# A change to a kernel

A Trainium2 kernel in Tile for eight cores. Each change is traced through the code before it is run; then its result is given, and at the end why.

## The inputs

From the reference program:

~~~python
kernel_name = 'mk_metaformer_d1_conv_nhwc256_r2_f0bee3'
~~~

The reference program's inputs, by name, type and shape, before any split over the cores:

~~~text
x: bfloat16 [4, 56, 56, 128]
L0_conv_w_reduce: bfloat16 [128, 32]
L0_conv_gamma: bfloat16 [32]
L0_conv_beta: bfloat16 [32]
L0_conv_mean: bfloat16 [32]
L0_conv_var: bfloat16 [32]
L0_conv_w_span: bfloat16 [32, 784]
L0_conv_b_span: bfloat16 [784]
L0_ffn_gate_w: bfloat16 [128, 8]
L0_ffn_gate_b: bfloat16 [8]
L0_ffn_W1: bfloat16 [8, 128, 256]
L0_ffn_b1: bfloat16 [8, 256]
L0_ffn_W2: bfloat16 [8, 256, 128]
L0_ffn_b2: bfloat16 [8, 128]
~~~

## The kernel

This version passes the check below.

~~~python
import ml_dtypes
import numpy as np
import concourse.bass as bass
import concourse.tile as tile
from concourse import mybir
BF = mybir.dt.bfloat16
F32 = mybir.dt.float32
ALU = mybir.AluOpType
ACT = mybir.ActivationFunctionType
AX = mybir.AxisListType
def input_shard_spec():
    return {"x": (("core_a", "core_b"), None, None, None)}
def _consts():
    eye = np.eye(128, dtype=np.float32)
    sst = np.zeros((128, 4, 128), np.float32)
    for c in range(128):
        sst[c, c // 8 % 4, c] = 1.0
    one = np.ones((128, 1), np.float32)
    one[0:32] = 0
    one[64:96] = 0
    w8 = np.tile(np.arange(8, 0, -1, dtype=np.float32)[None, :], (128, 8))
    return np.concatenate([eye, sst.reshape(128, -1), w8, one], axis=1).astype(ml_dtypes.bfloat16)
class _Order:
    def __init__(self, slots):
        self.units, self.slots = [], dict(slots)
    def add(self, name, engs, deps, prio, emit, take=None, free=(), extra=0.0):
        self.units.append(dict(name=name, engs=engs, deps=list(deps), prio=prio, emit=emit, take=[take] if isinstance(take, tuple) else (take or []),
                               free=list(free), extra=extra))
    TICK = 3.413
    def pe_end(self, t, spec, commit=False):
        cols, slots, w = spec
        k = int(t / self.TICK)
        dur = cols / (2400.0 if self.seen.get(k - 1, 0) >= 3060 else 1200.0) + 0.02
        pos, e, b0 = self.pos, t + dur, self.b0
        into = 256 - pos % 256
        if slots >= into:
            x = max(t + dur * into / slots, b0 + 3.65)
            e, b0 = x + dur * (1 - into / slots), x
        if commit:
            self.pos, self.b0 = pos + slots, b0
            k = int(e / self.TICK)
            self.seen[k] = self.seen.get(k, 0) + w
        return e
    def run(self, first=None, pos=0):
        self.pos, self.b0, self.seen = pos, -5.0, {-1: 4000}
        end, free_at, back = {}, {}, {k: [0.0] * n for k, n in self.slots.items()}
        held, on = {}, {}
        todo = list(self.units)
        todo.sort(key=lambda u: u["prio"])
        free_at.update(first or {})
        while todo:
            best, kept = None, {}
            for u in todo:
                if any(d not in end for d in u["deps"]):
                    continue
                t0 = 0.0
                es = set(u["engs"])
                for d in u["deps"]:
                    t0 = max(t0, end[d] + (0.13 if es == {on[d]} else 0.2 if on[d] == "PE" else 0.13))
                need = [o for o in u["take"] if o[1] not in held]
                if need:
                    pool = need[0][0]
                    n = len(need) + kept.get(pool, 0)
                    if pool not in kept:
                        kept[pool] = len(need)
                    if len(back[pool]) < n:
                        continue
                    t0 = max(t0, sorted(back[pool])[n - 1] + 0.15)
                for e, dur in u["engs"].items():
                    t = max(t0, free_at.get(e, 0.0))
                    if e == "PE":
                        dur = self.pe_end(t, dur) - t
                    key = (round((t + (0.0 if len(u["engs"]) == 1 else dur - min(u["engs"].values()))) / 0.15), u["prio"], t)
                    if best is None or key < best[0]:
                        best = (key, t, dur, e, u)
            assert best is not None, [u["name"] for u in todo][:10]
            _, t, dur, e, u = best
            todo.remove(u)
            for pool, owner in u["take"]:
                if owner not in held:
                    back[pool].remove(min(back[pool]))
                    held[owner] = pool
            if e == "PE":
                self.pe_end(t, u["engs"][e], True)
            free_at[e] = t + dur
            end[u["name"]] = t + dur + u["extra"]
            on[u["name"]] = e
            for o in u["free"]:
                back[held[o]].append(t + dur)
            u["emit"](e)
def kernel(tc, ins, outs):
    nc = tc.nc
    out = outs[0]
    x = ins["x"]
    names = {k.replace("L0_conv_", "").replace("L0_ffn_", ""): v for k, v in ins.items()}
    pid = nc.partition_id()
    half = pid % 2
    cst_np = _consts()
    cst = nc.inline_tensor(cst_np)
    zer = nc.inline_tensor(np.zeros((1, 8960), ml_dtypes.bfloat16))
    CH = [(0, 4), (4, 4), (8, 4), (12, 2)]
    HALVES = [(0, 8), (8, 6)]
    V, G, A, T = nc.vector, nc.gpsimd, nc.scalar, nc.tensor
    with tc.sbuf_pool(name="const", bufs=1) as cp, tc.sbuf_pool(name="big", bufs=1) as bp, \
            tc.tile_pool(name="dram", bufs=1, space=bass.MemoryType.DRAM) as dp, \
            tc.sbuf_pool(name="wk", bufs=2) as wk, tc.sbuf_pool(name="wk3", bufs=2) as wk3, \
            tc.psum_pool(name="ps", bufs=8) as ps, \
            tc.manual_schedule(engines={mybir.EngineType.PE, mybir.EngineType.Activation, mybir.EngineType.DVE}):
        DW = (10, 8)
        D = [dp.tile([16, 9, w * 128], BF, name=f"D{h}") for h, w in enumerate(DW)]
        C = dp.tile([2, 8, 896], BF, name="C")
        xt = bp.tile([128, 14, 128], BF, name="xt")
        row0 = nc.snap(half * 28)
        hrow = nc.snap(28 - half * 4)
        ztop = [nc.snap(16 - half * 16), nc.snap(16 - half * 8)]
        zbot = [nc.snap(half * 16), nc.snap(half * 8 + 8)]
        xi = x[0]
        GR = [(0, 9), (9, 5)]
        cf = cp.tile([128, cst_np.shape[1]], BF, name="cf")
        eps = cp.tile([128, 2], F32, name="eps")
        V.memset(eps[:, 0:1], 1e-6)
        V.memset(eps[:, 1:2], 1e-3)
        dum = cp.tile([1, 2], F32, name="dum")
        G.dma_start(out=cf[:], in_=cst[:, :])
        def own(eng, g, dx):
            b0, n = GR[g]
            eng.dma_start(out=xt[dx:112:4, b0:b0 + n, :],
                          in_=xi[bass.ds(row0, 28), :, :].rearrange("r (bx dx) c -> r dx bx c", dx=4)[:, dx, b0:b0 + n, :])
        def halo(eng, dx):
            eng.dma_start(out=xt[112 + dx:128:4, :, :],
                          in_=xi[bass.ds(hrow, 4), :, :].rearrange("r (bx dx) c -> r dx bx c", dx=4)[:, dx, :, :])
        for dx in range(4):
            own((nc.sync, nc.scalar)[dx % 2], 0, dx)
        for dx, e in enumerate((nc.sync, nc.scalar, G, G)):
            halo(e, dx)
        A.activation(dum[:, 0:1], eps[0:1, 0:1], ACT.Sqrt)
        for dx, e in enumerate((nc.sync, nc.sync, G, G)):
            own(e, 1, dx)
        ident = cf[:, 0:128]
        sst = cf[:, 128:640].rearrange("p (q s) -> p q s", q=4)
        o_ = 640
        w8 = cf[:112, o_:o_ + 64].rearrange("p (b e) -> p b e", e=8)
        onec = cf[:, o_ + 64:o_ + 65]
        bnr = cp.tile([4, 128], BF, name="bnr")
        G.memset(bnr[:], 0.0)
        for i, k in enumerate(("gamma", "beta", "mean", "var")):
            G.dma_start(out=bnr[i:i + 1, 0:32], in_=names[k][:].rearrange("(o p) -> o p", o=1))
        wrs = cp.tile([128, 32], BF, name="wrs")
        G.dma_start(out=wrs[:], in_=names["w_reduce"][:, :])
        wsp = cp.tile([128, 784], BF, name="wsp")
        V.memset(wsp[:], 0.0)
        for t in (0, 64):
            (nc.sync, G)[t // 64].dma_start(out=wsp[t:t + 32, :], in_=names["w_span"][:, :])
            (nc.sync, G)[t // 64].dma_start(out=wsp[t + 32:t + 33, :], in_=names["b_span"][:].rearrange("(o f) -> o f", o=1))
        b1r = cp.tile([16, 128], BF, name="b1r")
        nc.sync.dma_start(out=b1r[:], in_=names["b1"][:, :].rearrange("e (a h) -> (e a) h", a=2))
        xn = bp.tile([128, 26, 128], BF, name="xn")
        G.memset(xn[:, 0, :], 0.0)
        G.memset(xn[:, 15, :], 0.0)
        G.memset(xn[96:128, 16:26, :].rearrange("p b c -> p (b c)").bitcast(F32), 0.0)
        wr = cp.tile([128, 128], BF, name="wr")
        G.memset(wr[:], 0.0)
        G.tensor_copy(bnr[:, 64:96], bnr[:, 0:32])
        G.tensor_copy(wr[:, 0:32], wrs[:])
        G.tensor_copy(wr[:, 64:96], wrs[:])
        wpad = cp.tile([128, 16, 176], BF, name="wpad")
        G.memset(wpad[:].rearrange("p a b -> p (a b)").bitcast(F32), 0.0)
        mh = cp.tile([128, 4], F32, name="mh")
        G.memset(mh[:], -0.5)
        XI = [bp.tile([128, 7, w, 128], BF, name=f"XI{h}", tag=f"XI{h}") for h, w in enumerate(DW)]
        for h, w in enumerate(DW):
            G.dma_start(out=XI[h][120:128].rearrange("p a b c -> p (a b c)"),
                        in_=zer[0:1, 0:7 * w * 128].broadcast_to([8, 7 * w * 128]))
        gw = cp.tile([128, 8], BF, name="gw")
        G.dma_start(out=gw[:], in_=names["gate_w"][:, :])
        gb = cp.tile([112, 8], BF, name="gb")
        G.dma_start(out=gb[:], in_=names["gate_b"][:].rearrange("(o e) -> o e", o=1).broadcast_to([112, 8]))
        b2 = cp.tile([8, 128], BF, name="b2")
        G.dma_start(out=b2[:], in_=names["b2"][:, :])
        st = [bp.tile([128, n, 6], F32, name=f"st{h}") for h, (_, n) in enumerate(GR)]
        mv = [bp.tile([128, n, 2], F32, name=f"mv{h}") for h, (_, n) in enumerate(GR)]
        rs = [bp.tile([128, n], F32, name=f"rs{h}") for h, (_, n) in enumerate(GR)]
        nb1 = [bp.tile([128, n], F32, name=f"nb1{h}") for h, (_, n) in enumerate(GR)]
        def stats(h, i):
            V.bn_stats(st[h][:, i, :], xt[:, GR[h][0] + i, :])
        def aggr(h):
            for i in range(GR[h][1]):
                V.bn_aggr(mv[h][:, i, :], st[h][:, i, :])
        def rstd(h):
            A.activation(rs[h][:], mv[h][:, :, 1], ACT.Sqrt, bias=eps[:, 0:1])
        def rstd2(h):
            V.reciprocal(rs[h][:], rs[h][:])
            V.scalar_tensor_tensor(nb1[h][:], mv[h][:, :, 0], -1.0, rs[h][:], ALU.mult, ALU.mult)
        def norm(h, i, e):
            s_, d_ = xt[:, GR[h][0] + i, :], xn[:, 1 + GR[h][0] + i, :]
            if e is A:
                A.activation(d_, s_, ACT.Identity, bias=nb1[h][:, i:i + 1], scale=rs[h][:, i:i + 1])
            else:
                e.tensor_scalar(d_, s_, mv[h][:, i, 0:1], rs[h][:, i:i + 1], ALU.subtract, ALU.mult)
        def windows(h, eng):
            w, n = DW[h], HALVES[h][1]
            cs = slice(8 * h, 8 * h + w)
            eng.dma_start(out=D[h][:, 1:8, :].rearrange("n r f -> r n f"),
                          in_=xn[0:112, cs, :].rearrange("p b c -> p (b c)"))
            for r, z in ((0, ztop), (8, zbot)):
                nc.sync.dma_start(out=D[h][:, r, :],
                                  in_=xn[112:128, bass.ds(z[h], w), :].rearrange("p b c -> p (b c)"))
            ln = (6 * w + n) * 128
            last = [None, None]
            for hp in range(10):
                q, sh = (hp + 1) % 4, (hp + 1) // 4
                src = D[h][:].rearrange("(q d) r f -> q d (r f)", d=4)[q]
                for sw in range(3):
                    off = (sh * w + sw) * 128
                    last[(hp * 3 + sw) % 2] = (nc.sync, G)[(hp * 3 + sw) % 2].dma_start(
                        out=XI[h][hp * 12 + 4 * sw:hp * 12 + 4 * sw + 4].rearrange("p a b c -> p (a b c)")[:, 0:ln],
                        in_=src[:, off:off + ln])
            return last[0].ins
        for i in range(9):
            stats(0, i)
        aggr(0)
        rstd(0)
        stats(1, 0)
        stats(1, 1)
        rstd2(0)
        tb = cp.tile([128, 2], F32, name="tb")
        bns = cp.tile([128, 2], F32, name="bns")
        dm = ps.tile([128, 512], F32, name="dm", tag="ps")
        def warm(dst, n, k=1):
            for _ in range(k):
                T.matmul(dst[:, 0:n], lhsT=ident, rhs=cf[:, 0:n])
        warm(dm, 512, 14)
        pbn = ps.tile([128, 4], BF, name="pbn", tag="ps")
        T.transpose(pbn[:], bnr[:], ident[0:4, 0:4])
        warm(dm, 512, 3)
        A.activation(tb[:, 0:1], pbn[:, 3:4], ACT.Sqrt, bias=eps[0:128, 1:2])
        for i in (0, 3, 6):
            norm(0, i, A)
        for i in (1, 2, 4, 5, 7, 8):
            norm(0, i, V)
        xi0 = windows(0, nc.sync)
        V.reciprocal(tb[:, 0:1], tb[:, 0:1])
        V.tensor_tensor(bns[:, 0:1], tb[:, 0:1], pbn[:, 0:1], ALU.mult)
        stats(1, 2)
        V.tensor_tensor(tb[:, 1:2], bns[:, 0:1], pbn[:, 2:3], ALU.mult)
        stats(1, 3)
        V.scalar_tensor_tensor(bns[:, 1:2], tb[:, 1:2], -1.0, pbn[:, 1:2], ALU.mult, ALU.add)
        V.tensor_tensor(bns[:, 1:2], bns[:, 1:2], onec[0:128, :], ALU.add)
        rall = [None, None]
        def rtr(hf):
            b0, nbx = HALVES[hf]
            pt = ps.tile([128, 8, 128], BF, name="pt", tag="ps")
            for i in range(nbx):
                T.transpose(pt[:, i, 0:112], xn[0:112, 1 + b0 + i, :], ident[0:112, 0:112])
            xnT = bp.tile([128, 8, 112], BF, name=f"xnT{hf}")
            V.tensor_copy(xnT[:, 0:nbx, :], pt[:, 0:nbx, 0:112])
            return xnT
        def rmm(hf, xnT, b):
            hw = HALVES[hf][1] // 2
            pr = ps.tile([128, 512], F32, name="pr", tag="ps")
            T.matmul(pr[:, 0:hw * 112], lhsT=wr[:], rhs=xnT[:, hw * b:hw * b + hw, :])
            return pr
        def rrelu(hf, pr, b):
            hw = HALVES[hf][1] // 2
            A.activation(rall[hf][:, :, hw * 7 * b:hw * 7 * (b + 1)].rearrange("p n k -> p k n"),
                         pr[:, 0:hw * 112].rearrange("p (k n) -> p k n", n=16),
                         ACT.Relu, bias=bns[:, 1:2], scale=bns[:, 0:1])
        rall = [bp.tile([128, 16, n * 7], BF, name=f"ra{h}") for h, (_, n) in enumerate(HALVES)]
        xnT0 = rtr(0)
        warm(dm, 512, 5)
        prs = [rmm(0, xnT0, b) for b in range(2)]
        warm(dm, 512, 5)
        stats(1, 4)
        aggr(1)
        rstd(1)
        for b in range(2):
            rrelu(0, prs[b], b)
        V.tensor_copy(
            wpad[:, :, 0:156].rearrange("p g (a b) -> p g a b", b=12)[:, :, 3:10, 4:11],
            wsp[:].rearrange("p (g i j) -> p g i j", i=7, j=7))
        rstd2(1)
        for i in range(5):
            norm(1, i, V)
        A.activation(dum[:, 1:2], dum[:, 0:1], ACT.Gelu)
        dmc = cp.tile([1, 1], F32, name="dmc")
        V.tensor_copy(dmc[:], dm[0:1, 0:1])
        windows(1, nc.sync)
        w1 = cp.tile([128, 8, 256], BF, name="w1")
        w2 = cp.tile([128, 8, 2, 128], BF, name="w2")
        with tc.issue_after(xi0):
            nc.sync.dma_start(out=w1[:], in_=names["W1"][:, :, :].rearrange("e c h -> c e h"))
            nc.sync.dma_start(out=w2[:], in_=names["W2"][:, :, :].rearrange("e (a h) c -> h e a c", a=2))
        fin = bp.tile([112, 14, 128], BF, name="fin")
        b1c = cp.tile([128, 16], F32, name="b1c")
        Bt = [bp.tile([128, n * 7, 256], BF, name=f"B{h}") for h, (_, n) in enumerate(HALVES)]
        S = _Order({"ps": 8})
        s = {}
        def b1prep(e):
            pb = ps.tile([128, 16], BF, name="pb", tag="ps")
            T.transpose(pb[:], b1r[:], ident[0:16, 0:16])
            V.tensor_copy(b1c[:], pb[:])
        def bgen(hf, prio):
            nblk = HALVES[hf][1] * 7
            for g in range(16):
                def mm(e, g=g):
                    pgs = [ps.tile([128, 512], F32, name="pg", tag="ps") for t in range(2)]
                    for t in range(2 - 2 * hf):
                        T.matmul(pgs[t][:, 0:112], lhsT=wpad[64 * t:64 * t + 64, g, 0:128],
                                 rhs=rall[hf][64 * t:64 * t + 64, :, :].rearrange("p n k -> p (n k)")[:, 0:112])
                    for i in range(8):
                        for t in range(2):
                            px = 8 * t + i
                            off = (3 - px // 4) * 12 + 3 - px % 4
                            T.matmul(pgs[t][:, 0:nblk * 8].rearrange("p (b s) -> p b s", s=8)[:, :, i],
                                     lhsT=wpad[64 * t:64 * t + 64, g, off:off + 128],
                                     rhs=rall[hf][64 * t:64 * t + 64, px, :])
                    s["pg", hf, g] = pgs
                def ev(e, g=g, t=0):
                    dst = Bt[hf][:, :, g * 16 + 8 * t:g * 16 + 8 * t + 8]
                    src = s["pg", hf, g][t][:, 0:nblk * 8].rearrange("p (n s) -> p n s", s=8)
                    if e == "ACT":
                        A.activation(dst, src, ACT.Copy)
                    else:
                        V.tensor_copy(dst, src)
                nm = f"bg{hf}.{g}"
                S.add(nm, {"PE": (8 * nblk + (0 if hf else 112), 32 + (0 if hf else 4), 450)}, [f"r{hf}"], prio, mm, take=[("ps", nm + "0"), ("ps", nm + "1")])
                c_ = nblk * 8
                for t in range(2):
                    S.add(f"be{hf}.{g}.{t}", {"ACT": c_ * 0.00083 + 0.06, "DVE": c_ * 0.00104 + 0.07}, [nm], prio,
                          (lambda ev, t: lambda e: ev(e, t=t))(ev, t), free=[nm + str(t)])
        def main(ci, prio):
            c0, nb = CH[ci]
            hf = 0 if c0 < HALVES[1][0] else 1
            cl = slice(c0 - HALVES[hf][0], c0 - HALVES[hf][0] + nb)
            def res(e):
                s["tp", ci] = ps.tile([128, 4, 128], F32, name="tp", tag="ps")
                T.matmul(s["tp", ci][:, 0:nb, :], lhsT=ident[0:112, :], rhs=xt[0:112, c0:c0 + nb, :], start=True, stop=True)
            bd = [f"XI{hf}"] + ([f"pm{ci - 1}.{CH[ci - 1][1] - 1}"] if ci else []) + [f"be{hf}.{g}.{t}" for g in range(16) for t in range(2)]
            S.add(f"res{ci}", {"PE": (512, 2, 512)}, bd, prio, res, take=("ps", f"tp{ci}"))
            def pmm(e, i):
                pm = s["pm", ci, i] = ps.tile([128, 7, 64], F32, name="pm", tag="ps")
                bl = c0 + i - HALVES[hf][0]
                for by in range(7):
                    for j in range(4):
                        T.matmul(pm[32 * j:32 * j + 32, by, :], lhsT=XI[hf][:, by, bl, 32 * j:32 * j + 32],
                                 rhs=Bt[hf][:, bl * 7 + by, 64 * j:64 * j + 64])
            def cp_(e, i):
                P = s["P", ci, i] = wk.tile([128, 4, 112], BF, name="P", bufs=4)
                o_, i_ = P[:].rearrange("c g (y p) -> c y g p", p=16), s["pm", ci, i][:].rearrange("c y (g p) -> c y g p", p=16)
                if e == "ACT":
                    A.activation(o_, i_, ACT.Copy)
                else:
                    V.tensor_copy(o_, i_)
            def ssum(e, i):
                for g in range(4):
                    T.matmul(s["tp", ci][0:112, i, :], lhsT=s["P", ci, i][:, g, :], rhs=sst[:, g, :],
                             start=False, stop=True, skip_group_check=True)
            at = lambda f, i: lambda e: f(e, i)
            for i in range(nb):
                S.add(f"pm{ci}.{i}", {"PE": (448, 56, 448)}, bd, prio, at(pmm, i), take=("ps", f"pm{ci}.{i}"))
                S.add(f"P{ci}.{i}", {"DVE": 0.54, "ACT": 0.46}, [f"pm{ci}.{i}"], prio, at(cp_, i), free=[f"pm{ci}.{i}"])
                S.add(f"S{ci}.{i}", {"PE": (512, 8, 512)}, [f"P{ci}.{i}", f"res{ci}"], prio, at(ssum, i))
        def ln2(ci, prio):
            c0, nb = CH[ci]
            u = lambda nm, shp, dt=F32: bp.tile(shp, dt, name=f"{nm}{ci}")
            hf, j0 = ci // 2, c0 - HALVES[ci // 2][0]
            if j0 == 0:
                s["xT", hf] = bp.tile([128, 8, 112], BF, name=f"xT{hf}")
            st2, mv2, rs2 = u("st2", [112, 4, 6]), u("mv2", [112, 4, 2]), u("rs2", [112, 4])
            xn2, xT = u("xn2", [112, 4, 128], BF), s["xT", hf][:, j0:j0 + nb]
            def sta(e):
                ts = s["tp", ci]
                for i in range(nb):
                    V.bn_stats(st2[:, i, :], ts[0:112, i, :])
                for i in range(nb):
                    V.bn_aggr(mv2[:, i, :], st2[:, i, :])
            def rst(e):
                G.tensor_scalar(rs2[:, 0:nb], mv2[:, 0:nb, 1], 1e-5, None, ALU.add)
                G.tensor_tensor(rs2[:, 0:nb], rs2[:, 0:nb], mh[0:112, 0:nb], ALU.pow)
            def nrm(e):
                for i in range(nb):
                    V.tensor_scalar(xn2[:, i, :], s["tp", ci][0:112, i, :], mv2[:, i, 0:1], rs2[:, i:i + 1], ALU.subtract, ALU.mult)
            def tr(e):
                p = s["px", ci] = ps.tile([128, 4, 112], BF, name="px_", tag="ps")
                for i in range(nb):
                    T.transpose(p[:, i, :], xn2[:, i, :], ident[0:112, 0:112])
            def cpy(e):
                if e == "ACT":
                    A.activation(xT[:, 0:nb, :], s["px", ci][:, 0:nb, :], ACT.Copy)
                else:
                    V.tensor_copy(xT[:, 0:nb, :], s["px", ci][:, 0:nb, :])
            S.add(f"st{ci}", {"DVE": 0.275 * nb + 0.13}, [f"S{ci}.{i}" for i in range(nb)], prio, sta)
            S.add(f"rs{ci}", {"Pool": 0.35 + 0.2 * nb}, [f"st{ci}"], prio, rst)
            S.add(f"nr{ci}", {"DVE": 0.32 * nb}, [f"rs{ci}"], prio, nrm)
            S.add(f"tr{ci}", {"PE": (128 * nb, 2 * nb, 112 * nb)}, [f"nr{ci}"], prio, tr, take=("ps", f"px{ci}"))
            S.add(f"xT{ci}", {"DVE": 0.08 * nb, "ACT": 0.1 * nb}, [f"tr{ci}"], prio, cpy, free=[f"px{ci}"])
        def gate(ci, prio):
            nb = HALVES[ci][1]
            cs = (2 * ci, 2 * ci + 1)
            sm_ = lambda nm, dt=F32: bp.tile([112, 8, 8], dt, name=f"{nm}{ci}")
            s4_ = lambda nm: bp.tile([112, 8], F32, name=f"{nm}{ci}")
            N = lambda t_: t_[:, 0:nb]
            bc = lambda t_: t_[:, 0:nb].unsqueeze(2).broadcast_to([112, nb, 8])
            lg, m1, d, t_, nu, de, E_, cw, cwb = (sm_(n_) if n_ != "m1" else s4_(n_) for n_ in
                                                  ("lg", "m1", "d", "t_", "nu", "de", "E_", "cw", "cwf"))
            cwb = sm_("cwb", BF)
            smm, rc, d2, m2 = s4_("smm"), s4_("rc"), sm_("d2"), s4_("m2")
            cwT = bp.tile([8, 8, 112], BF, name=f"cwT{ci}")
            xT = s["xT", ci]
            def pl(e):
                p = s["pl", ci] = ps.tile([112, 8, 8], F32, name="pl", tag="ps")
                for i in range(nb):
                    T.matmul(p[:, i, :], lhsT=xT[:, i, :], rhs=gw[:])
            tt = lambda o, i0, i1, op: lambda: V.tensor_tensor(N(o), N(i0), i1() if callable(i1) else N(i1), op)
            red = lambda o, i0, op: lambda: V.tensor_reduce(N(o), N(i0), AX.X, op)
            bct = lambda t_: lambda: bc(t_)
            d_ = 0.055 + nb * 0.01
            sca, mxa, oha, scb, mxb, ohb = sm_("sca"), s4_("mxa"), sm_("oha"), sm_("scb"), s4_("mxb"), sm_("ohb")
            chain = [
                ("lg", lambda: V.tensor_tensor(N(lg), N(s["pl", ci]), gb[:].unsqueeze(1).broadcast_to([112, nb, 8]), ALU.add), [f"pl{ci}"]),
                ("m1", red(m1, lg, ALU.max), ["lg"]),
                ("d", tt(d, lg, bct(m1), ALU.subtract), ["m1"]),
                ("sca", lambda: V.scalar_tensor_tensor(N(sca), N(d), 0.0, N(w8), ALU.is_ge, ALU.mult), ["d"]),
                ("mxa", red(mxa, sca, ALU.max), ["sca"]),
                ("oha", tt(oha, sca, bct(mxa), ALU.is_equal), ["mxa"]),
                ("d2", lambda: V.scalar_tensor_tensor(N(d2), N(oha), -1e30, N(d), ALU.mult, ALU.add), ["oha"]),
                ("m2", red(m2, d2, ALU.max), ["d2"]),
                ("d3", tt(d2, d2, bct(m2), ALU.subtract), ["m2"]),
                ("scb", lambda: V.scalar_tensor_tensor(N(scb), N(d2), 0.0, N(w8), ALU.is_ge, ALU.mult), ["d3"]),
                ("mxb", red(mxb, scb, ALU.max), ["scb"]),
                ("ohb", tt(ohb, scb, bct(mxb), ALU.is_equal), ["mxb"]),
                ("cw", tt(cw, oha, ohb, ALU.add), ["ohb"]),
                ("de", lambda: V.reciprocal(N(de), N(de)), ["nd"]),
                ("E", tt(E_, nu, de, ALU.mult), ["de"]),
                ("sm", red(smm, E_, ALU.add), ["E"]),
                ("rc", lambda: V.reciprocal(N(rc), N(smm)), ["sm"]),
                ("cx", tt(cw, cw, E_, ALU.mult), ["E", "cw"]),
                ("cn", tt(cwb, cw, bct(rc), ALU.mult), ["cx", "rc"]),
            ]
            def th(e):
                A.activation(N(t_), N(d), ACT.Tanh, scale=0.5)
            def nd(e):
                G.tensor_scalar(N(nu), N(t_), 1.0, None, ALU.add)
                G.tensor_scalar(N(de), N(t_), -1.0, 1.0, ALU.mult, ALU.add)
            def pc(e):
                p = s["pc", ci] = ps.tile([8, 8, 112], BF, name="pc", tag="ps")
                for i in range(nb):
                    T.transpose(p[:, i, :], cwb[:, i, :], ident[0:112, 0:112])
            def ct(e):
                V.tensor_copy(cwT[:, 0:nb, :], s["pc", ci][:, 0:nb, :])
                G.dma_start(out=C[ci, :, 0:nb * 112], in_=cwT[:, 0:nb, :].rearrange("e b p -> e (b p)"))
                cwc = s["cwc", ci] = bp.tile([128, 8, nb * 112], BF, name=f"cwc{ci}")
                for h in range(2):
                    G.dma_start(out=cwc[:, 4 * h:4 * h + 4, :],
                                in_=C[ci:ci + 1, 4 * h:4 * h + 4, 0:nb * 112].broadcast_to([128, 4, nb * 112]))
            def bb(e, k):
                for i in range(CH[k][1]):
                    T.matmul(s["tp", k][0:112, i, :], lhsT=cwT[:, CH[k][0] - HALVES[ci][0] + i, :], rhs=b2[:], start=False,
                             stop=True, skip_group_check=True)
            S.add(f"pl{ci}", {"PE": (16 * nb, 2 * nb, 8 * nb)}, [f"xT{k}" for k in cs], prio, pl, take=("ps", f"pl{ci}"))
            if True:
                runs = [chain[:3], chain[3:13], chain[13:]]
                chain = [(r[-1][0], (lambda r: lambda: [f() for _, f, _ in r])(r), dp, len(r)) for r, dp in
                         zip(runs, ([f"pl{ci}"], ["d"], ["nd", "cw"]))]
            else:
                chain = [c + (1,) for c in chain]
            for nm, fn, deps, n in chain:
                S.add(f"g{nm}{ci}", {"DVE": 0.45 if nm == "de" else n * (d_ + 0.13) - 0.13 + (0.35 if n == 6 else 0)},
                      [f"g{k}{ci}" if k != f"pl{ci}" else k for k in deps], prio,
                      (lambda fn: lambda e: fn())(fn), free=[f"pl{ci}"] if nm in ("lg", "d") and deps[0] == f"pl{ci}" else ())
            S.add(f"th{ci}", {"ACT": 0.14}, [f"gd{ci}"], 0, th)
            S.add(f"gnd{ci}", {"Pool": 0.6}, [f"th{ci}"], prio, nd)
            S.add(f"pc{ci}", {"PE": (16 * nb, 2 * nb, 8 * nb)}, [f"gcn{ci}"], prio, pc, take=("ps", f"pc{ci}"))
            S.add(f"ct{ci}", {"DVE": 0.5}, [f"pc{ci}"], prio, ct, free=[f"pc{ci}"])
            S.add(f"cwc{ci}", {"DMA": 0.1}, [f"ct{ci}"], prio, lambda e: None, extra=7.5)
            S.add(f"cwd{ci}", {"DMA": 0.1}, [f"cwc{ci}"], prio, lambda e: None, extra=2.5)
            for k in cs:
                S.add(f"bb{k}", {"PE": (128 * CH[k][1], 2 * CH[k][1], 8 * CH[k][1])}, [f"ct{ci}", f"nr{k}"], prio,
                      (lambda k: lambda e: bb(e, k))(k))
        def experts(ci, pe, py):
            c0, nb = CH[ci]
            n_ = nb * 112
            j0 = c0 - HALVES[ci // 2][0]
            seq = lambda nm, q, back: [nm % divmod(q - back, 8)] if q >= back else []
            for e_ in range(8):
                for a in range(2):
                    def w1m(e, e_=e_, a=a):
                        p = s["ph", ci, e_, a] = ps.tile([128, 448], F32, name="ph", tag="ps")
                        T.matmul(p[:, 0:n_], lhsT=w1[:, e_, a * 128:(a + 1) * 128], rhs=s["xT", ci // 2][:, j0:j0 + nb, :])
                    def gl(e, e_=e_, a=a):
                        if a == 0:
                            s["hs", ci, e_] = wk.tile([128, 2, 448], BF, name="hs", bufs=24)
                        A.activation(s["hs", ci, e_][:, a, 0:n_], s["ph", ci, e_, a][:, 0:n_], ACT.Gelu,
                                     bias=b1c[:, 2 * e_ + a:2 * e_ + a + 1])
                    S.add(f"ph{ci}.{e_}.{a}", {"PE": (n_, 2, n_)}, [f"xT{ci}"] + seq("gl%d.%d." + str(a), 8 * ci + e_, 1), pe + e_ * 0.001, w1m, take=("ps", f"ph{ci}.{e_}.{a}"))
                    S.add(f"gl{ci}.{e_}.{a}", {"ACT": n_ * 0.00104 + 0.05}, [f"ph{ci}.{e_}.{a}"] + ([f"gl{ci}.{e_}.0"] if a else [f"w2{ci - 3}.{e_}"] if ci > 2 else []), pe + e_ * 0.001, gl,
                          free=[f"ph{ci}.{e_}.{a}"])
                def ml(e, e_=e_):
                    hs = s["hs", ci, e_]
                    V.tensor_tensor(hs[:, :, 0:n_], hs[:, :, 0:n_],
                                    s["cwc", ci // 2][:, e_, j0 * 112:j0 * 112 + n_].unsqueeze(1).broadcast_to([128, 2, n_]), ALU.mult)
                def w2m(e, e_=e_):
                    for i in range(nb):
                        m = min(128, n_ - i * 112)
                        for a in range(2):
                            T.matmul(s["tp", ci][0:m, i, :], lhsT=s["hs", ci, e_][:, a, i * 112:i * 112 + m],
                                     rhs=w2[:, e_, a, :], start=False, stop=True, skip_group_check=True)
                S.add(f"ml{ci}.{e_}", {"DVE": n_ * 0.00104 + 0.07},
                      [f"gl{ci}.{e_}.0", f"gl{ci}.{e_}.1", f"cw{'cd'[e_ // 4]}{ci // 2}"], py + e_ * 0.001, ml)
                S.add(f"w2{ci}.{e_}", {"PE": (256 * nb, 4 * nb, 256 * nb)}, [f"ml{ci}.{e_}", f"bb{ci}"], py + e_ * 0.001, w2m)
            def fn(e):
                bs = slice(c0, c0 + nb)
                if e == "ACT":
                    A.activation(fin[:, bs, :], s["tp", ci][0:112, 0:nb, :], ACT.Copy)
                else:
                    V.tensor_copy(fin[:, bs, :], s["tp", ci][0:112, 0:nb, :])
            S.add(f"fn{ci}", {"DVE": 0.14 * nb + 0.07, "ACT": 0.107 * nb + 0.06}, [f"w2{ci}.{e_}" for e_ in range(8)], py, fn, free=[f"tp{ci}"])
        S.add("r0", {"nil": 0.0}, [], 0, lambda e: None)
        bgen(0, 1)
        S.add("b1", {"PE": (16, 2, 2)}, ["be0.15.0"], 2, b1prep)
        def r1t(e):
            pt = s["pt"] = ps.tile([128, 8, 128], BF, name="pt", tag="ps")
            for i in range(6):
                T.transpose(pt[:, i, 0:112], xn[0:112, 9 + i, :], ident[0:112, 0:112])
        def r1c(e):
            s["xnT1"] = bp.tile([128, 8, 112], BF, name="xnT1")
            V.tensor_copy(s["xnT1"][:, 0:6, :], s["pt"][:, 0:6, 0:112])
        def r1m(e, b=0):
            s["pr", b] = rmm(1, s["xnT1"], b)
        S.add("r1t", {"PE": (700, 12, 600)}, ["be0.2.0"], 1.5, r1t, take=("ps", "pt"))
        S.add("r1c", {"DVE": 0.45}, ["r1t"], 1, r1c, free=["pt"])
        for b in range(2):
            S.add(f"r1m{b}", {"PE": (336, 2, 336)}, ["r1c"], 1, (lambda b: lambda e: r1m(e, b))(b), take=("ps", f"pr{b}"))
            S.add(f"r1{b}", {"ACT": 0.55}, [f"r1m{b}"], 1, (lambda b: lambda e: rrelu(1, s["pr", b], b))(b), free=[f"pr{b}"])
        S.add("r1", {"nil": 0.0}, ["r10", "r11"], 1, lambda e: None)
        for h in range(2):
            S.add(f"XI{h}", {"nil": 0.0}, [], 0, lambda e: None, extra=(10.5, 21.0)[h])
        for ci in range(4):
            pr_ = (2, 2.1, 2.3, 2.4)[ci]
            main(ci, pr_)
            ln2(ci, pr_)
            if ci % 2:
                gate(ci // 2, pr_)
            experts(ci, (2.06, 2.5, 3.3, 3.4)[ci], (4.5, 5.5, 6.5, 6.6)[ci])
        bgen(1, 2.05)
        S.run({"DVE": 0.7, "ACT": 1.2}, 180)
        FX = [bp.tile([128, 7, w, 128], BF, name=f"FX{h}", tag=f"XI{h}") for h, w in enumerate(DW)]
        F, o_ = [], [0, 0]
        for i, (_, n) in enumerate(CH):
            fx = FX[i // 2][0:112].rearrange("p a b c -> p (a b c)")[:, o_[i // 2]:o_[i // 2] + n * 1024]
            F.append(fx.rearrange("p (h b d c) -> p h b d c", h=2, b=n, d=4))
            o_[i // 2] += n * 1024
        with tc.collective(replica_groups=[list(range(8))], shared_outs=[f[:] for f in FX], sems=4) as cc:
            for ci, (c0, nb) in enumerate(CH):
                Fc = F[ci]
                ov = out.rearrange("n (h r) w c -> (n h) r w c", h=2)[:, :, 4 * c0:4 * (c0 + nb), :].rearrange("g r w c -> g r (w c)")
                for h2 in range(2):
                    for dx in range(4):
                        cc.remote_dma_broadcast_einops(
                            Fc[:, h2, :, dx, :], fin[56 * h2 + dx:56 * h2 + 56:4, c0:c0 + nb, :],
                            remote_sem=cc.sems[ci], repeat="R p b c -> S (R p) b c")
                cc.wait_inc(cc.sems[ci], 128, acquire=[Fc])
                for h2 in range(2):
                    nc.sync.dma_start(out=ov[:, 14 * h2:14 * h2 + 14, :], in_=Fc[:, h2, :, :, :].rearrange("p b d c -> p (b d c)"))
~~~

## The check

Each version is built for the chip and then run in the instruction-level simulator with its race detector on. The run must end, and the outputs must be finite and agree with the reference within bounds. A version can fail by a data race, a semaphore race, a deadlock, NaN or inf, wrong values, a read of memory that it has not written, or a refusal by the build. The simulator fills memory that was never written with NaN and refuses most reads of bytes that still belong to an earlier tile. Tile gives a tile its slot at its first write; tiles of one tag take their slots in the order in which the code first writes them, while other ready work may be reordered; a deadlock over slots is found when the kernel is built.

## Change 1, to the kernel above

~~~diff
--- before.py
+++ after.py
@@ -100,6 +100,7 @@
     zer = nc.inline_tensor(np.zeros((1, 8960), ml_dtypes.bfloat16))
     CH = [(0, 4), (4, 4), (8, 4), (12, 2)]
     HALVES = [(0, 8), (8, 6)]
+    GG = [(0,), (1,), (2, 3)]
     V, G, A, T = nc.vector, nc.gpsimd, nc.scalar, nc.tensor
     with tc.sbuf_pool(name="const", bufs=1) as cp, tc.sbuf_pool(name="big", bufs=1) as bp, \
             tc.tile_pool(name="dram", bufs=1, space=bass.MemoryType.DRAM) as dp, \
@@ -108,7 +109,7 @@
             tc.manual_schedule(engines={mybir.EngineType.PE, mybir.EngineType.Activation, mybir.EngineType.DVE}):
         DW = (10, 8)
         D = [dp.tile([16, 9, w * 128], BF, name=f"D{h}") for h, w in enumerate(DW)]
-        C = dp.tile([2, 8, 896], BF, name="C")
+        C = dp.tile([len(GG), 8, 896], BF, name="C")
         xt = bp.tile([128, 14, 128], BF, name="xt")
         row0 = nc.snap(half * 28)
         hrow = nc.snap(28 - half * 4)
@@ -395,8 +396,8 @@
             S.add(f"tr{ci}", {"PE": (128 * nb, 2 * nb, 112 * nb)}, [f"nr{ci}"], prio, tr, take=("ps", f"px{ci}"))
             S.add(f"xT{ci}", {"DVE": 0.08 * nb, "ACT": 0.1 * nb}, [f"tr{ci}"], prio, cpy, free=[f"px{ci}"])
         def gate(ci, prio):
-            nb = HALVES[ci][1]
-            cs = (2 * ci, 2 * ci + 1)
+            cs = GG[ci]
+            b0, nb, hf = CH[cs[0]][0], sum(CH[k][1] for k in cs), cs[0] // 2
             sm_ = lambda nm, dt=F32: bp.tile([112, 8, 8], dt, name=f"{nm}{ci}")
             s4_ = lambda nm: bp.tile([112, 8], F32, name=f"{nm}{ci}")
             N = lambda t_: t_[:, 0:nb]
@@ -406,7 +407,7 @@
             cwb = sm_("cwb", BF)
             smm, rc, d2, m2 = s4_("smm"), s4_("rc"), sm_("d2"), s4_("m2")
             cwT = bp.tile([8, 8, 112], BF, name=f"cwT{ci}")
-            xT = s["xT", ci]
+            xT = s["xT", hf][:, b0 - HALVES[hf][0]:b0 - HALVES[hf][0] + nb]
             def pl(e):
                 p = s["pl", ci] = ps.tile([112, 8, 8], F32, name="pl", tag="ps")
                 for i in range(nb):
@@ -455,19 +456,16 @@
                                 in_=C[ci:ci + 1, 4 * h:4 * h + 4, 0:nb * 112].broadcast_to([128, 4, nb * 112]))
             def bb(e, k):
                 for i in range(CH[k][1]):
-                    T.matmul(s["tp", k][0:112, i, :], lhsT=cwT[:, CH[k][0] - HALVES[ci][0] + i, :], rhs=b2[:], start=False,
+                    T.matmul(s["tp", k][0:112, i, :], lhsT=cwT[:, CH[k][0] - b0 + i, :], rhs=b2[:], start=False,
                              stop=True, skip_group_check=True)
             S.add(f"pl{ci}", {"PE": (16 * nb, 2 * nb, 8 * nb)}, [f"xT{k}" for k in cs], prio, pl, take=("ps", f"pl{ci}"))
-            if True:
-                runs = [chain[:3], chain[3:13], chain[13:]]
-                chain = [(r[-1][0], (lambda r: lambda: [f() for _, f, _ in r])(r), dp, len(r)) for r, dp in
-                         zip(runs, ([f"pl{ci}"], ["d"], ["nd", "cw"]))]
-            else:
-                chain = [c + (1,) for c in chain]
+            runs = [chain[:3], chain[3:13], chain[13:]]
+            chain = [(r[-1][0], (lambda r: lambda: [f() for _, f, _ in r])(r), dp, len(r)) for r, dp in
+                     zip(runs, ([f"pl{ci}"], ["d"], ["nd", "cw"]))]
             for nm, fn, deps, n in chain:
-                S.add(f"g{nm}{ci}", {"DVE": 0.45 if nm == "de" else n * (d_ + 0.13) - 0.13 + (0.35 if n == 6 else 0)},
+                S.add(f"g{nm}{ci}", {"DVE": n * (d_ + 0.13) - 0.13 + (0.35 if n == 6 else 0)},
                       [f"g{k}{ci}" if k != f"pl{ci}" else k for k in deps], prio,
-                      (lambda fn: lambda e: fn())(fn), free=[f"pl{ci}"] if nm in ("lg", "d") and deps[0] == f"pl{ci}" else ())
+                      (lambda fn: lambda e: fn())(fn), free=[f"pl{ci}"] if nm == "d" else ())
             S.add(f"th{ci}", {"ACT": 0.14}, [f"gd{ci}"], 0, th)
             S.add(f"gnd{ci}", {"Pool": 0.6}, [f"th{ci}"], prio, nd)
             S.add(f"pc{ci}", {"PE": (16 * nb, 2 * nb, 8 * nb)}, [f"gcn{ci}"], prio, pc, take=("ps", f"pc{ci}"))
@@ -481,6 +479,8 @@
             c0, nb = CH[ci]
             n_ = nb * 112
             j0 = c0 - HALVES[ci // 2][0]
+            gi = [ci in g for g in GG].index(True)
+            g0 = c0 - CH[GG[gi][0]][0]
             seq = lambda nm, q, back: [nm % divmod(q - back, 8)] if q >= back else []
             for e_ in range(8):
                 for a in range(2):
@@ -498,7 +498,7 @@
                 def ml(e, e_=e_):
                     hs = s["hs", ci, e_]
                     V.tensor_tensor(hs[:, :, 0:n_], hs[:, :, 0:n_],
-                                    s["cwc", ci // 2][:, e_, j0 * 112:j0 * 112 + n_].unsqueeze(1).broadcast_to([128, 2, n_]), ALU.mult)
+                                    s["cwc", gi][:, e_, g0 * 112:g0 * 112 + n_].unsqueeze(1).broadcast_to([128, 2, n_]), ALU.mult)
                 def w2m(e, e_=e_):
                     for i in range(nb):
                         m = min(128, n_ - i * 112)
@@ -506,7 +506,7 @@
                             T.matmul(s["tp", ci][0:m, i, :], lhsT=s["hs", ci, e_][:, a, i * 112:i * 112 + m],
                                      rhs=w2[:, e_, a, :], start=False, stop=True, skip_group_check=True)
                 S.add(f"ml{ci}.{e_}", {"DVE": n_ * 0.00104 + 0.07},
-                      [f"gl{ci}.{e_}.0", f"gl{ci}.{e_}.1", f"cw{'cd'[e_ // 4]}{ci // 2}"], py + e_ * 0.001, ml)
+                      [f"gl{ci}.{e_}.0", f"gl{ci}.{e_}.1", f"cw{'cd'[e_ // 4]}{gi}"], py + e_ * 0.001, ml)
                 S.add(f"w2{ci}.{e_}", {"PE": (256 * nb, 4 * nb, 256 * nb)}, [f"ml{ci}.{e_}", f"bb{ci}"], py + e_ * 0.001, w2m)
             def fn(e):
                 bs = slice(c0, c0 + nb)
@@ -539,8 +539,9 @@
             pr_ = (2, 2.1, 2.3, 2.4)[ci]
             main(ci, pr_)
             ln2(ci, pr_)
-            if ci % 2:
-                gate(ci // 2, pr_)
+            for gi, cs in enumerate(GG):
+                if cs[-1] == ci:
+                    gate(gi, pr_ + 0.01)
             experts(ci, (2.06, 2.5, 3.3, 3.4)[ci], (4.5, 5.5, 6.5, 6.6)[ci])
         bgen(1, 2.05)
         S.run({"DVE": 0.7, "ACT": 1.2}, 180)
~~~

### Trace

1. The diff by hunk.
 - `GG = [(0,), (1,), (2, 3)]`: three gate groups in place of two.
 - `C` grows from `[2, 8, 896]` to `[3, 8, 896]` in DRAM.
 - `gate` head: `cs`, `b0`, `nb`, `hf` come from `GG`. All its `sm_`/`s4_`/`cwT` tiles in `bp` are now made three times.
 - `xT` in `gate` becomes a slice of `s["xT", hf]`.
 - `bb` indexes `cwT` from `b0`; the `if True` is flattened, with the `free` test and the duration simplified.
 - `experts`: `gi` and `g0`; `ml` reads `s["cwc", gi]` and depends on `cwc{gi}`/`cwd{gi}`.
 - Driver: a gate is called when `cs[-1] == ci`, at `pr_ + 0.01`.

2. Group arithmetic. Gate 0 has b0=0, nb=4, hf=0; gate 1 has b0=4, nb=4, hf=0; gate 2 has b0=8, nb=6, hf=1. The slices of `xT` are 0:4, 4:8 and 0:6, inside the 8 blocks. `s["xT", hf]` is set in `ln2` when `j0 == 0`, at ci 0 and 2, before gates 0 and 2 are called. Gate 1 finds the hf=0 entry. Data is ordered by `[f"xT{k}" for k in cs]`, with Tile tracking beneath. No stale block is read.

3. DRAM and `cwc`. `ct` writes `C[ci, :, 0:nb * 112]`, widths 448, 448 and 672, all within 896. The read takes the same widths from row `ci`. `C` has rows 0 to 2, so the last trip is in bounds. `cwc0` and `cwc1` are `[128, 8, 448]` and `cwc2` is `[128, 8, 672]`.

4. Does `ml` read the right columns? ci=0: gi=0, g0=0, columns 0:448. ci=1: gi=1, g0=4-4=0, columns 0:448. ci=2: gi=2, g0=0. ci=3: gi=2, g0=12-8=4, columns 448:672. Every read is covered by the writes of step 3, and `cwc{gi}`/`cwd{gi}` exist for gi 0 to 2. `bb` for k=3 takes `cwT` blocks 4 and 5, written by `ct2` with nb=6. The values hold.

5. Chain names. The list has 19 entries; index 2 is `d`, index 12 is `cw`, index 18 is `cn`. The runs have 3, 10 and 6 entries, ending in `gd`, `gcw` and `gcn`, which `th`, `nd` and `pc` rely on. `pl` is freed at `gd`, whose run holds `lg`, the only reader of that bank. The duration test on "de" matched no run name, so its removal alters nothing.

6. Can the new suffix 2 collide with a tile name? `d` with ci=2 becomes `d2`, while the other family is `d20`, `d21`, `d22`. `m1` and `m2` give `m10` to `m12` and `m20` to `m22`. `ln2` has `rs20`, `st20` and the like. `b2` and `w2` are in `cp`. All differ, so the third set does not share slots with an earlier one; it needs room of its own.

7. PSUM. The extra gate takes one more `pl` and one more `pc`, each a bank of the eight and each taken through `take` and returned at `gd` or `ct`. `_Order.run` emits a unit that takes banks only when enough of the eight slots are free, so banks are taken in emitted order. `hs` has 24 slots, three chunks of eight; `gl3.e` follows `w20.e`, and `seq` keeps the chunks in order. No cycle is visible.

8. SBUF bytes per partition, rounded to 32. The third gate adds: 13 fp32 `[.,8,8]` tiles (lg, d, t_, nu, de, E_, cw, cwf, d2, sca, oha, scb, ohb) = 3328; `cwb` 128; six `s4_` = 192; `cwT` 8·112·2 = 1792. That is 5440 bytes. `cwc` goes from 14336+10752 to 7168+7168+10752: no growth.

9. Total of `const`: cf 1440, eps and dum 64, bnr 256, wrs 64, wsp 1568, b1r 256, wr 256, wpad 5632, mh/gw/gb 96, b2 256, tb/bns/dmc 96, w1 and w2 8192, b1c 64: 18240.

10. Total of `big` without gates: xt 3584, xn 6656, XI0 17920, XI1 14336 (FX shares their tags), stats 704, xnT 3584, ra 3136, fin 3584, B0 28672, B1 21504, xT 3584, four `ln2` sets of 1184 = 4736, cwc 25088: 137088. `wk`: P 4·896 = 3584 and hs 24·1792 = 43008: 46592; `wk3` is empty.

11. Sum before: 18240 + 137088 + 2·5440 + 46592 = 212800. The Trainium skill's SBUF page gives 224 KiB active less 16 KiB for the software descriptor rings, about 208 KiB = 212992 bytes. The passing code fits with 192 bytes spare, so the count agrees with it. Sum after: 218240, which is 5248 over.

12. Could something shrink it? `cwf` is never written; if it takes no slot, three sets save 768 and the sum is 217472, still 4480 over. Pools `const`, `big` and `wk` are open together in one `with`, and `big` has bufs=1 with one tag per name for the gate tiles, so no closed pool returns space. Gate 0's tiles keep their own tags after use. The carveout is needed, since `G.dma_start` is used throughout. The exact allocator limit is not printed; the rest follows from the shapes.

13. Weighing: indices, dependencies, PSUM banks and names all close. The one fault is space: a third set of gate tiles beside a nearly full SBUF, certain on every schedule and met at allocation, before any simulation. The forecast is a build refusal for lack of SBUF, with the remaining doubt on whether the usable limit is really 208 KiB.

Verdict before the run: the build refuses it (chance of passing: 16 in 100).

### Result

The version was refused by the build.

~~~text
ValueError: Not enough space for pool "wk" with 45.5 kb per partition, max_allocated=0 in MemoryType.SB. There was 40.21875 kb per partition left
Pool allocated at kernel.py:129
~~~

## Trying a fix

Steps 8 to 13 found it. Pool "wk" needs 45.5 KiB, step 10's 46592 bytes, and 40.21875 KiB are left: 5408 short. Step 8's 5440 for the third gate set exceeds the earlier spare of 32. Sizing `sm_` and `cwT` by `nb` supplies the room and keeps three groups.

~~~diff
--- before.py
+++ after.py
@@ -399,5 +399,5 @@
             cs = GG[ci]
             b0, nb, hf = CH[cs[0]][0], sum(CH[k][1] for k in cs), cs[0] // 2
-            sm_ = lambda nm, dt=F32: bp.tile([112, 8, 8], dt, name=f"{nm}{ci}")
+            sm_ = lambda nm, dt=F32: bp.tile([112, nb, 8], dt, name=f"{nm}{ci}")
             s4_ = lambda nm: bp.tile([112, 8], F32, name=f"{nm}{ci}")
             N = lambda t_: t_[:, 0:nb]
@@ -407,5 +407,5 @@
             cwb = sm_("cwb", BF)
             smm, rc, d2, m2 = s4_("smm"), s4_("rc"), sm_("d2"), s4_("m2")
-            cwT = bp.tile([8, 8, 112], BF, name=f"cwT{ci}")
+            cwT = bp.tile([8, nb, 112], BF, name=f"cwT{ci}")
             xT = s["xT", hf][:, b0 - HALVES[hf][0]:b0 - HALVES[hf][0] + nb]
             def pl(e):
~~~

With 4, 4 and 6 blocks, thirteen fp32 tiles save 4160 bytes, `cwb` saves 160 and `cwT` saves 2240: 6560 against 5408, leaving 1152. All uses stop at `nb`, and `bb` indexes from `b0`, so no access leaves a tile. The emitted order of the extra gate has not yet been simulated; a hidden PSUM slot or ordering fault is the remaining risk, but the banks and dependencies close. Chance of passing: 88 in 100.

The patched version passed the check.

The pass confirms that the room sufficed and that no second fault the check catches lay behind the refusal; the patched version was not run on a chip. The patch cures the fault for the check: memory is really released, no order is added, and all three gate groups stay. The two edits were tested only together, but by their sizes neither alone reaches 5408. Dropping the unwritten `cwf` would save at most 768 bytes, too little alone.

## Why change 1 failed

Pools that are open together must fit one partition together, whatever the schedule; the message shows the rule at work. Without `offset=`, a `bufs=1` pool keeps a separate place for each tag, here one per name for the gate tiles, so tiles that carry `{ci}` add up over the groups. Before the change only two such sets existed, and a margin of 32 bytes protected the kernel.

On a chip. The build refuses this version, so no program exists and nothing reaches a chip.

The trace in hindsight. Steps 8 to 11 decided it. Step 11 is slightly off: "192 bytes spare" is 32, and "5248 over" is 5408. The itemised shapes recount as written, so 160 bytes of the budget are taken by something the printed code does not show, or the limit is that much lower. Step 12's doubt about `cwf` is settled: had each set been 256 bytes smaller, the growth would be 5184, and the kernel before the change would have lacked 224 bytes for `wk`, yet it was built. So `cwf` is counted, and "4480 over" falls away. Step 12 is right that the allocator limit is not printed. Step 5 is loose in one place: `gnd` waits on `th`, and `gcw` is waited for by the last run, `gcn`, not by `nd`; nothing turned on it. Step 13's judgement that space was the one fault is borne out by the patched version, which passed with the order of units unchanged.

To carry over. When a change splits a stage into more groups whose tiles carry the group index in their names, add up the extra set in bytes, each tile times its buffers, against what is left once every pool open at the same time has its room, counting tiles that are created but never written.
